# A change to a kernel

A Trainium2 kernel in raw Bass. Each change is traced through the code before it is run; then its result is given, and at the end why.

## The inputs

From the reference program:

~~~python
kernel_name = 'mk_gnn_resnorm_d2_gnn_r32_51dab5'
~~~

The reference program's inputs, by name, type and shape:

~~~text
x: float32 [96, 1024]
src: int32 [3072]
dst: int32 [3072]
edge_type_5: int32 [3072]
edge_type_8: int32 [3072]
L0_gnn_edge_type_weights: float32 [4]
L0_gnn_wq: float32 [1024, 1024]
L0_gnn_bq: float32 [1024]
L0_gnn_wk: float32 [1024, 1024]
L0_gnn_bk: float32 [1024]
L0_gnn_wv: float32 [1024, 1024]
L0_gnn_bv: float32 [1024]
L0_gnn_wiq: float32 [1024, 1024]
L0_gnn_biq: float32 [1024]
L0_gnn_wik: float32 [1024, 1024]
L0_gnn_bik: float32 [1024]
L0_gnn_wiv: float32 [1024, 1024]
L0_gnn_biv: float32 [1024]
L0_gnn_wo: float32 [1024, 1024]
L0_gnn_bo: float32 [1024]
L1_gnn_weight: float32 [8, 1024, 1024]
L1_gnn_root: float32 [1024, 1024]
L1_gnn_bias: float32 [1024]
L1_gnn_w_gate: float32 [2048, 1024]
L1_gnn_b_gate: float32 [1024]
~~~

## The kernel

This version passes the check below. Parts that the changes do not touch are left out, as marked.

~~~python
from contextlib import ExitStack
import concourse.bass as bass
from concourse import mybir
NODES = 96
EDGES = 3072
FEATURES = 1024
HEADS = 16
HEAD_DIM = FEATURES // HEADS
RELATIONS = 8
CLASSES = 4
P = 128
CHUNKS = FEATURES // P
BANK = 512
HALVES = FEATURES // BANK
QUARTERS = 4
CHUNKS_PER_QUARTER = CHUNKS // QUARTERS
QUARTER = CHUNKS_PER_QUARTER * FEATURES
MATRICES = 18
RAW_SLOTS = 2 * QUARTERS
SPLIT_SLOTS = 4
PLAIN = (0, 4)
MIXED = 7
EDGE_CHUNKS = EDGES // P
SPAN = CHUNKS * NODES
K, Q, K2, Q2, V, V2, OUT, ROOT, REL0 = range(9)
GATE_X, GATE_U = MATRICES - 2, MATRICES - 1
HEADS_PER_GROUP = 4
# ... lines 28 to 41 left out
def gnn_block(nc, weights, xT, x, edge_rows, edge_pair, type_weights, bias_T, bias_rows, out):
# ... lines 43 to 46 left out
    GROUP = HEADS_PER_GROUP * NODES
    with ExitStack() as ctx:
        def sb(name, shape, dt):
            return ctx.enter_context(nc.sbuf_tensor(name, shape, dt))
        def sem(name):
            return ctx.enter_context(nc.semaphore(name))
        raw = sb("raw", [P, RAW_SLOTS, QUARTER], f32)
        high = sb("high", [P, SPLIT_SLOTS, FEATURES], f32r)
        low = sb("low", [P, SPLIT_SLOTS, FEATURES], f32r)
        full_op = [sb(f"full_op{s}", [P, SPAN], f32) for s in range(3)]
# ... lines 57 to 61 left out
        src_hot = area[:, 8832:9984].bitcast(bf16)
# ... lines 63 to 68 left out
        means = area[:, 0:RELATIONS * SPAN]
        tanh_u = area[0:NODES, 6144:7168]
        tanh_less_x = area[0:NODES, 7168:8192]
        twice_x1 = area[0:NODES, 8192:9216]
        adj = area[0:NODES, 9216:9984]
        natural = sb("natural", [NODES, FEATURES], f32)
        resid = sb("resid", [NODES, FEATURES], f32)
        x1 = sb("x1", [NODES, FEATURES], f32)
# ... lines 77 to 92 left out
        index = sb("index", [P, CLASSES * NODES], i16)
# ... lines 94 to 96 left out
        edge_c = sb("edge_c", [P, 4, EDGE_CHUNKS], f32)
# ... lines 98 to 112 left out
        bias_of = sb("bias_of", [NODES, NODES], f32)
        degree = sb("degree", [NODES, RELATIONS], f32)
        degree_inv = sb("degree_inv", [NODES, RELATIONS], f32)
        mask = sb("mask", [NODES, NODES], f32)
# ... lines 117 to 126 stand in the diff
        TR = 4
        U = 4
        X1_T = 2
        SCORE_BANKS = [6, 2, 3, 7]
        PV_BANKS = [4, 5, 2, 3]
# ... lines 132 to 138 stand in the diff
        split_free = sem("split_free")
        high_ready = sem("high_ready")
        low_ready = sem("low_ready")
        full_ready = sem("full_ready")
# ... lines 143 to 151 left out
        first_in = sem("first_in")
        v_natural = sem("v_natural")
        v_transposed, v_full, v_high = sem("v_transposed"), sem("v_full"), sem("v_high")
        attn_full, attn_high = sem("attn_full"), sem("attn_high")
        opened_ready = sem("opened_ready")
        rows_clear = sem("rows_clear")
# ... lines 158 to 163 stand in the diff
        kind_a, kind_e, kind_l = sem("kind_a"), sem("kind_e"), sem("kind_l")
        scores_ready = sem("scores_ready")
        max_ready = sem("max_ready")
# ... lines 167 to 173 left out
        degree_ready, diag_ready, inverse_ready = sem("degree_ready"), sem("diag_ready"), sem("inverse_ready")
        adj_ready, adj_high_ready, adj_low_ready = sem("adj_ready"), sem("adj_high_ready"), sem("adj_low_ready")
        resid_ready = sem("resid_ready")
# ... lines 177 to 186 stand in the diff
        HALF_COLS = [slice(half * BANK, (half + 1) * BANK) for half in range(HALVES)]
        def arrivals(matrix):
            return 16 * (matrix // 2 + 1)
        def used(matrix):
            return SPLIT_SLOTS + splits_before(matrix + 1)
        def split_chunks(matrix):
            todo = [c for c in range(CHUNKS) if c not in plain_chunks(matrix)]
            return [(n, c, matrix % 2 * QUARTERS + c // CHUNKS_PER_QUARTER, c % CHUNKS_PER_QUARTER * FEATURES,
                     (splits_before(matrix) + n) % SPLIT_SLOTS) for n, c in enumerate(todo)]
        block = ctx.enter_context(nc.Block())
        @block.sync
        def _(sp):
            sp.dma_start(full_op[X_OP][:, :], xT).then_inc(xT_in, 16)
            sp.dma_start(raw[:, 0, 0:FEATURES], weights[0, :, 0:FEATURES]).then_inc(first_in, 16)
            sp.dma_start(raw[:, 0, FEATURES:QUARTER], weights[0, :, FEATURES:QUARTER]).then_inc(raw_in[0], 16)
            for slot in range(1, RAW_SLOTS):
                sp.dma_start(raw[:, slot, :], weights[slot, :, :]).then_inc(raw_in[slot], 16)
                if slot == 2:
                    sp.dma_start(biases[:, :, :], bias_T).then_inc(biases_in, 16)
            sp.dma_start(resid[:, :], x).then_inc(x_in, 16)
            sp.wait_ge(rows_clear, 1)
            for r in range(3):
                sp.dma_start(rows[32 * r:32 * r + 1, :], bias_rows[r:r + 1, :]).then_inc(rows_in, 16)
            def load_pair(before, trip, step):
                for slot in range(RAW_SLOTS):
                    parity, quarter = divmod(slot, QUARTERS)
                    matrix, last = before + parity, quarter * CHUNKS_PER_QUARTER + CHUNKS_PER_QUARTER - 1
                    made = splits_before(matrix) + sum(c not in plain_chunks(matrix) for c in range(last + 1))
                    if any(c // CHUNKS_PER_QUARTER == quarter for c in plain_chunks(matrix)):
                        sp.wait_ge(split_free, trip * step + (SPLIT_SLOTS + made))
                    else:
                        sp.wait_ge(low_ready, trip * step + made)
                    src = weights[(before + 2) * QUARTERS + slot:, :, :][bass.ds(trip * RAW_SLOTS, 1), :, :]
                    sp.dma_start(raw[:, slot, :], src.rearrange("a p n -> (a p) n")).then_inc(raw_in[slot], 16)
            with sp.Fori(0, 3) as trip:
                load_pair(K, trip, 2 * splits(K))
# ... lines 223 to 231 stand in the diff
            nc.gpsimd.memset(ident[:, :], 0.0).then_inc(split_free, SPLIT_SLOTS)
            nc.gpsimd.memset(not_later[:, :, :], BIG_KEY).then_inc(consts, 1)
            pool.wait_ge(consts, 1)
# ... lines 235 to 255 left out
        def _(act):
# ... lines 257 to 260 left out
            def split_high(matrix, ns, trip=None):
                for n, chunk, slot, at, ring in [x for x in split_chunks(matrix) if x[0] in ns]:
                    loads, taken = arrivals(matrix), splits_before(matrix) + n + 1
                    if trip is not None:
                        loads, taken = trip * 16 + loads, trip * (2 * CHUNKS) + taken
                    act.wait_ge(raw_in[slot], loads)
                    act.wait_ge(split_free, taken)
                    nc.scalar.copy(high[:, ring, :], raw[:, slot, at:at + FEATURES]).then_inc(high_ready, 1)
            def copy_natural(matrix, bank, before):
                act.wait_ge(split_free, used(matrix))
                if before:
                    act.wait_ge(transposed, before)
                nc.scalar.copy(natural[:, :].rearrange("n (b f) -> n b f", b=HALVES),
                               psum[0:NODES, bank:bank + 2, :]).then_inc(natural_ready, 1)
# ... lines 275 to 287 left out
            nc.scalar.activation(kind_exp[:, :], kind_abs[:, :], ACT.Exp, scale=-1.0).then_inc(kind_e, 1)
            act.wait_ge(kind_e, 1)
            act.wait_ge(consts, CONST_ALL)
            nc.scalar.activation(kind_log[:, :], kind_exp[:, :], ACT.Ln,
                                 bias=ones[0:NODES, 0:1]).then_inc(kind_l, 1)
# ... lines 293 to 300 left out
            def exponentials(group):
                act.wait_ge(max_ready, group + 1)
                for h in range(group * HEADS_PER_GROUP, (group + 1) * HEADS_PER_GROUP):
                    cols = slice(h * NODES, (h + 1) * NODES)
                    last = nc.scalar.activation(probs[:, cols], probs[:, cols], ACT.Exp,
                                                bias=neg_max[:, h:h + 1], accum_out=exp_sum[:, h:h + 1])
                last.then_inc(exp_ready, 1)
            def copy_probs_T(group):
                act.wait_ge(probs_T_ready, group + 1)
                nc.scalar.copy(probs_T[:, group * GROUP:(group + 1) * GROUP],
                               psum[0:NODES, SCORE_BANKS[group], 0:GROUP]).then_inc(probs_T_copied, 1)
            def high_half(s, half, full, made):
                cols = slice(half * GROUP, (half + 1) * GROUP)
                act.wait_ge(full, half + 1)
                nc.scalar.copy(high_op[s][:, cols], full_op[s][:, cols]).then_inc(made, 1)
# ... lines 316 to 319 left out
            nc.scalar.copy(rows_high, rows[:, :]).then_inc(rows_high_ready, 1)
# ... lines 321 to 325 left out
            for half, cols in enumerate(HALF_COLS):
                nc.scalar.copy(natural[:, cols], psum[0:NODES, half, :]).then_inc(v_natural, 1)
            exponentials(1)
            high_half(X_OP, 0, v_full, v_high)
            high_half(X_OP, 1, v_full, v_high)
# ... lines 331 to 337 stand in the diff
            split_high(V2, range(5, 6))
            split_high(OUT, range(1))
            copy_probs_T(2)
            act.wait_ge(split_free, used(V2))
            nc.scalar.copy(v2.rearrange("n (b f) -> n b f", b=HALVES),
                           psum[0:NODES, 0:2, :]).then_inc(v2_ready, 1)
            copy_probs_T(3)
# ... lines 345 to 351 stand in the diff
            act.wait_ge(opened_ready, 3)
            for half, cols in enumerate(HALF_COLS):
                act.wait_ge(x1_ready, half + 1)
                nc.scalar.copy(x1_high[:, cols], x1[:, cols]).then_inc(x1_high_ready, 1)
            high_from_psum(X_OP, 0, 5)
            high_from_psum(X_OP, 1, 6)
            split_high(ROOT, range(3, 5))
# ... lines 359 to 374 stand in the diff
                split_high(REL0, range(1, CHUNKS), trip)
                split_high(REL0 + 1, range(1), trip)
                mean_operand(1, trip * 2 + 1, trip * (2 * CHUNKS) + used(REL0 - 1))
                split_high(REL0 + 1, range(1, CHUNKS), trip)
            split_high(GATE_X, range(3))
            act.wait_ge(v_transposed, HALVES)
# ... lines 381 to 385 left out
            split_high(GATE_X, range(7, CHUNKS))
            split_high(GATE_U, range(2))
            nc.scalar.preload_act_table(ACT.Tanh)
            split_high(GATE_U, range(2, CHUNKS))
            nc.scalar.activation(tanh_u.rearrange("n (b f) -> n b f", b=HALVES), psum[0:NODES, U:U + 2, :],
                                 ACT.Tanh).then_inc(tanh_ready, 1)
# ... lines 392 to 397 stand in the diff
            def step(instruction):
                steps[0] += 1
                instruction.then_inc(dve_step, 1)
            def split_low(matrix, ns, trip=None):
                for n, chunk, slot, at, ring in [x for x in split_chunks(matrix) if x[0] in ns]:
                    made = splits_before(matrix) + n + 1
                    if trip is not None:
                        made = trip * (2 * CHUNKS) + made
                    dve.wait_ge(high_ready, made)
                    nc.vector.tensor_tensor(low[:, ring, :], raw[:, slot, at:at + FEATURES],
                                            high[:, ring, :].bitcast(f32), ALU.subtract).then_inc(low_ready, 1)
            def low_operand(s, n):
                dve.wait_ge(high_op_ready, n)
                nc.vector.tensor_tensor(low_op[s][:, :], full_op[s][:, :], high_op[s][:, :].bitcast(f32),
                                        ALU.subtract).then_inc(op_ready[s], 1)
            def low_from_psum(s, half, n):
                cols = slice(half * GROUP, (half + 1) * GROUP)
                dve.wait_ge(high_op_ready, n)
                nc.vector.tensor_tensor(low_op[s][:, cols], psum[:, X1_T + half, 0:GROUP],
                                        high_op[s][:, cols].bitcast(f32), ALU.subtract).then_inc(op_ready[s], 1)
            def biased_operand(s, n):
                dve.wait_ge(transposed, n + 1)
                nc.vector.tensor_tensor(
# ... lines 421 to 423 left out
                    .broadcast_to([P, 2, CHUNKS // 2, NODES]), ALU.add).then_inc(full_ready, 1)
# ... lines 425 to 429 left out
            nc.vector.scalar_tensor_tensor(kind_abs[:, :], kind[:, :], -1.0, kind[:, :],
                                           ALU.mult, ALU.max).then_inc(kind_a, 1)
# ... lines 432 to 440 left out
            dve.wait_ge(dve_step, steps[0])
            step(nc.vector.scalar_tensor_tensor(tmp_b[:, :], type5_c, CLASSES - 1.0, tmp_a[:, :], ALU.add, ALU.add))
            step(nc.vector.tensor_scalar(count_w[:, :], count_at[:, :], PACK - 1.0, 1.0, ALU.mult, ALU.add))
            dve.wait_ge(dve_step, steps[0])
            step(nc.vector.tensor_tensor(digit[:, :], tmp_b[:, :], powers[:, :].bitcast(bf16), ALU.mult))
            step(nc.vector.scalar_tensor_tensor(tmp_a[:, :], count_at[:, :], -4.0, type8_c, ALU.mult, ALU.add))
            dve.wait_ge(dve_step, steps[0])
            step(nc.vector.scalar_tensor_tensor(count_at[:, :], tmp_a[:, :], float(NODES), dst_c, ALU.mult, ALU.add))
            def nearest_later(banks):
                for n in banks:
                    dve.wait_ge(keys_ready, n + 1)
# ... lines 452 to 458 stand in the diff
            dve.wait_ge(kind_l, 1)
            step(nc.vector.scalar_tensor_tensor(kind_bias[:, :], kind[:, :], 0.0, kind_log[:, :], ALU.max, ALU.add))
            nearest_later(range(3, 6))
            dve.wait_ge(keys_used, EDGE_CHUNKS // 4)
            dve.wait_ge(dve_step, steps[0])
            step(nc.vector.scalar_tensor_tensor(mask_w[:, :], nearest[:, :], 0.0, digit[:, :], ALU.is_gt, ALU.mult))
            dve.wait_ge(dve_step, steps[0])
# ... lines 466 to 477 stand in the diff
            def count_hots(first, count):
                with dve.Fori(0, count // HOT_STEP) as i:
                    for chunk in (i * HOT_STEP + (first + n) for n in range(HOT_STEP)):
                        nc.vector.tensor_scalar(count_hot[:, bass.ds(chunk * GROUP, GROUP)], index[:, :],
# ... lines 482 to 493 stand in the diff
            split_low(K2, range(2, 4))
# ... lines 495 to 511 stand in the diff
            dve.wait_ge(history_read, 1)
            step(nc.vector.tensor_scalar(mask[:, :], history[:, :], 0.0, NO_EDGE, ALU.is_equal, ALU.mult))
            step(nc.vector.tensor_scalar(last_kind[:, :], history[:, :].bitcast(i32), KIND_BITS, None,
                                         ALU.bitwise_and))
            dve.wait_ge(dve_step, steps[0])
            for k in range(CLASSES):
                step(nc.vector.tensor_scalar(by_kind[:, k, :], last_kind[:, :], float(k << KIND_SHIFT),
                                             kind_bias[:, k:k + 1], ALU.is_equal, ALU.mult))
            dve.wait_ge(dve_step, steps[0])
            step(nc.vector.tensor_reduce(bias_of[:, :], by_kind[:, :, :].rearrange("s k d -> s d k"),
                                         axis=AX.X, op=ALU.add))
            dve.wait_ge(dve_step, steps[0])
# ... lines 524 to 528 left out
            def masked_scores(group):
                dve.wait_ge(scores_ready, group + 1)
                dve.wait_ge(dve_step, steps[0])
# ... lines 532 to 536 left out
                dve.wait_ge(dve_step, steps[0])
                nc.vector.tensor_reduce(group_cols(neg_max, group), head_view(group), axis=AX.X, op=ALU.max,
                                        negate=True).then_inc(max_ready, 1)
            def normalise(group):
                dve.wait_ge(exp_ready, group + 1)
                step(nc.vector.reciprocal(group_cols(exp_inv, group), group_cols(exp_sum, group)))
                dve.wait_ge(dve_step, steps[0])
                nc.vector.tensor_tensor(
                    head_view(group), head_view(group),
                    group_cols(exp_inv, group).unsqueeze(2).broadcast_to([NODES, HEADS_PER_GROUP, NODES]),
                    ALU.mult).then_inc(probs_ready, 1)
            def low_half(s, half, made):
                cols = slice(half * GROUP, (half + 1) * GROUP)
                dve.wait_ge(made, half + 1)
                nc.vector.tensor_tensor(low_op[s][:, cols], full_op[s][:, cols],
                                        high_op[s][:, cols].bitcast(f32), ALU.subtract).then_inc(op_ready[s], 1)
# ... lines 553 to 559 stand in the diff
            split_low(V2, range(1))
            normalise(0)
            split_low(V2, range(1, 2))
            for half in range(HALVES):
                dve.wait_ge(v_transposed, half + 1)
                nc.vector.tensor_tensor(
# ... lines 566 to 568 left out
                    .broadcast_to([P, CHUNKS // 2, NODES]), ALU.add).then_inc(v_full, 1)
# ... lines 570 to 576 left out
            nc.vector.tensor_tensor(rows_low, rows[:, :], rows_high.bitcast(f32),
                                    ALU.subtract).then_inc(rows_low_ready, 1)
# ... lines 579 to 583 left out
            for i in range(GROUPS):
                dve.wait_ge(pv_ready, i + 1)
                both = psum[:, PV_BANKS[i], 0:4 * NODES].rearrange("p (k h d) -> p k h d", k=2, h=2)
                into = full_op[0][:, :].rearrange("p (k d) -> p k d", k=CHUNKS)
                for h in range(2):
                    part = slice(h * HEAD_DIM, (h + 1) * HEAD_DIM)
                    last = nc.vector.tensor_tensor(
                        into[part, 2 * i:2 * i + 2, :], both[part, :, h, :],
                        biases[part, V2, 2 * i:2 * i + 2].unsqueeze(2).broadcast_to([HEAD_DIM, 2, NODES]), ALU.add)
                if i % 2:
                    last.then_inc(attn_full, 1)
                if i == 2:
                    low_half(0, 0, attn_high)
# ... lines 597 to 603 stand in the diff
            dve.wait_ge(split_free, used(OUT))
            for half, cols in enumerate(HALF_COLS):
                nc.vector.tensor_tensor(resid[:, cols], psum[0:NODES, half, :], resid[:, cols],
# ... lines 607 to 615 stand in the diff
            dve.wait_ge(dve_step, steps[0])
            for cols in HALF_COLS:
                nc.vector.tensor_scalar(x1[:, cols], resid[:, cols], moments[:, 0, 0:1], rstd[:, 0:1],
                                        ALU.subtract, ALU.mult).then_inc(x1_ready, 1)
# ... lines 620 to 625 left out
            dve.wait_ge(dve_step, steps[0])
            step(nc.vector.tensor_scalar(counts[:, GROUP:2 * GROUP], hi_count[:, :], ROUND, ROUND, ALU.add, ALU.subtract))
            dve.wait_ge(dve_step, steps[0])
            nc.vector.scalar_tensor_tensor(counts[:, 0:GROUP], counts_f[:, GROUP:2 * GROUP], -PACK, packed,
                                           ALU.mult, ALU.add).then_inc(counts_ready, 1)
            for half, cols in enumerate(HALF_COLS):
                dve.wait_ge(x1_high_ready, half + 1)
                nc.vector.tensor_tensor(x1_low[:, cols], x1[:, cols], x1_high[:, cols].bitcast(f32),
                                        ALU.subtract).then_inc(x1_low_ready, 1)
# ... lines 635 to 637 left out
            dve.wait_ge(dve_step, steps[0])
            step(nc.vector.reciprocal(degree_inv[:, :], degree[:, :]))
            dve.wait_ge(dve_step, steps[0])
            nc.vector.tensor_tensor(degree_diag.rearrange("d (r n) -> d r n", r=RELATIONS),
                                    ident[0:NODES, 0:NODES].unsqueeze(1).broadcast_to([NODES, RELATIONS, NODES]),
# ... lines 643 to 648 stand in the diff
                cols = slice(half * GROUP, (half + 1) * GROUP)
                last = nc.vector.tensor_tensor(adj[:, cols], psum[0:NODES, bank, 0:GROUP], counts_f[:, cols], ALU.mult)
            last.then_inc(adj_ready, 1)
            dve.wait_ge(adj_ready, 1)
# ... lines 653 to 677 stand in the diff
                split_low(REL0, range(1, CHUNKS), trip)
                split_low(REL0 + 1, range(1), trip)
                mean_low_operand(1, trip * 2 + 1, trip * 2 + 7)
                split_low(REL0 + 1, range(1, CHUNKS), trip)
            split_low(GATE_X, range(6))
            low_from_psum(0, 0, 14)
            split_low(GATE_X, range(6, 7))
            low_from_psum(0, 1, 15)
            split_low(GATE_X, range(7, CHUNKS))
            split_low(GATE_U, range(CHUNKS))
            dve.wait_ge(tanh_ready, 1)
            step(nc.vector.tensor_tensor(tanh_less_x, tanh_u, x1[:, :], ALU.subtract))
            for half, cols in enumerate(HALF_COLS):
                dve.wait_ge(dve_step, steps[0])
                dve.wait_ge(z_ready, half + 1)
                step(nc.vector.tensor_tensor(resid[:, cols], psum[0:NODES, half, :], tanh_less_x[:, cols], ALU.mult))
# ... lines 694 to 749 stand in the diff
                    b, at = divmod(k, CHUNKS // 2)
                    last = nc.tensor.transpose(psum[:, bank + b, at * NODES:(at + 1) * NODES],
                                               source[:, k * P:(k + 1) * P], ident[0:NODES, 0:NODES])
                return last
            def transpose_product(n):
# ... lines 755 to 757 left out
                else:
                    pe.wait_ge(keys_used, EDGE_CHUNKS // 4)
                transposes(TR, natural).then_inc(transposed, 1)
            def open_with_bias(acc, row):
                at = 32 * row
                for b in range(HALVES):
                    cols = slice(b * BANK, (b + 1) * BANK)
                    add(psum[0:NODES, acc + b, :], ones_r[at:at + 1, :], rows_high[at:at + 1, cols], start=True)
                    last = add(psum[0:NODES, acc + b, :], ones_r[at:at + 1, :], rows_low[at:at + 1, cols])
                last.then_inc(opened_ready, 1)
            def transpose_edges():
                pe.wait_ge(consts, CONST_IDENT)
                pe.wait_ge(edge_f_ready, 1)
                nc.tensor.transpose(psum[:, 6, 0:4 * EDGE_CHUNKS], edge_f[:, :],
                                    ident[0:4 * EDGE_CHUNKS, 0:4 * EDGE_CHUNKS]).then_inc(edges_T, 1)
            def key_differences(banks):
# ... lines 774 to 776 left out
                for bank in banks:
                    into = psum[:, KEY_BANKS[bank], :]
                    add(into, key_w[:, :], pair_b[:, bank * BANK:(bank + 1) * BANK], start=True)
                    for j in range(4):
                        edges = slice(bank * BANK + j * P, bank * BANK + (j + 1) * P)
                        add(into[:, j * P:(j + 1) * P], pair_b[:, edges], neg_key_w[:, :])
# ... lines 783 to 788 stand in the diff
                    last = add(psum[0:NODES, 6, 0:NODES], src_hot[:, nodes], mask_hot[:, nodes],
                               start=c == 0, stop=c == EDGE_CHUNKS - 1)
                last.then_inc(history_ready, 1)
            def count_edges(chunks):
                pe.wait_ge(count_hot_ready, chunks[-1] + 1)
                for c in chunks:
                    last = add(psum[0:NODES, 6, 0:GROUP], src_hot[:, c * NODES:(c + 1) * NODES],
                               count_hot[:, c * GROUP:(c + 1) * GROUP], start=c == 0, stop=c == EDGE_CHUNKS - 1)
                return last
            def sum_degrees():
                pe.wait_ge(counts_ready, 1)
                for r in range(RELATIONS):
                    last = add(psum[0:NODES, DEGREE_BANK, 2 * r:2 * r + 2], counts[:, r * NODES:(r + 1) * NODES],
                               ones_r[:, 0:2], start=True, stop=True)
                last.then_inc(degree_ready, 1)
            def spread_inverses():
                pe.wait_ge(diag_ready, 1)
                for half, bank in enumerate(INVERSE_BANKS):
                    last = add(psum[0:NODES, bank, 0:GROUP], ones[0:NODES, 0:NODES],
                               degree_diag[:, half * GROUP:(half + 1) * GROUP], start=True, stop=True)
                last.then_inc(inverse_ready, 1)
            def scores(groups):
                for group in groups:
                    if SCORE_BANKS[group] == 6:
                        pe.wait_ge(history_read, 1)
                    part = slice(group % 2 * HEAD_DIM, (group % 2 + 1) * HEAD_DIM)
                    for j in range(HEADS_PER_GROUP):
                        chunk, at = group // 2 * HEADS_PER_GROUP + j, j * NODES
                        nodes = slice(chunk * NODES, (chunk + 1) * NODES)
                        last = add(psum[0:NODES, SCORE_BANKS[group], at:at + NODES], full_op[1][part, nodes],
                                   full_op[0][part, nodes], start=True, stop=True)
                    last.then_inc(scores_ready, 1)
            def transpose_probs(groups):
                for group in groups:
                    pe.wait_ge(probs_ready, group + 1)
                    for j in range(HEADS_PER_GROUP):
                        at = j * NODES
                        last = nc.tensor.transpose(psum[0:NODES, SCORE_BANKS[group], at:at + NODES],
                                                   probs[:, group * GROUP + at:group * GROUP + at + NODES],
                                                   ident[0:NODES, 0:NODES])
                    last.then_inc(probs_T_ready, 1)
            pe.wait_ge(xT_in, 16)
            product(K, X_OP, 0, before={1: lambda: pe.wait_ge(op_ready[X_OP], 1)},
                    between={2: transpose_edges, 4: lambda: key_differences(range(3)),
# ... lines 833 to 835 left out
            product(K2, 0, 0, before={0: lambda: pe.wait_ge(full_ready, K + 1), 1: lambda: pe.wait_ge(op_ready[0], 1)},
                    between={2: lambda: transpose_product(Q)})
            product(Q2, 1, 2, before={0: lambda: pe.wait_ge(full_ready, Q + 1), 1: lambda: pe.wait_ge(op_ready[1], 1)},
                    between={2: lambda: transpose_product(K2)})
# ... lines 840 to 848 left out
            product(V2, X_OP, 0,
                    before={0: lambda: pe.wait_ge(v_full, 1), 1: lambda: pe.wait_ge(op_ready[X_OP], 2),
                            4: lambda: pe.wait_ge(op_ready[X_OP], 3)},
                    between={4: lambda: transpose_probs([1]), 6: lambda: transpose_probs([2])})
# ... lines 853 to 858 left out
            for i in range(GROUPS):
                for k in range(2):
                    chunk = 2 * i + k
                    last = add(psum[:, PV_BANKS[i], k * 2 * NODES:(k + 1) * 2 * NODES],
# ... lines 863 to 865 left out
                last.then_inc(pv_ready, 1)
            pe.wait_ge(rows_low_ready, 1)
            open_with_bias(0, 0)
            product(OUT, 0, 0, opened=True,
                    before={0: lambda: pe.wait_ge(attn_full, 1), 1: lambda: pe.wait_ge(op_ready[0], 2),
# ... lines 871 to 873 left out
            pe.wait_ge(resid_ready, HALVES)
            open_with_bias(0, 2)
            for half in range(HALVES):
                pe.wait_ge(x1_ready, half + 1)
                transposes(X1_T, x1, range(half * CHUNKS // 2, (half + 1) * CHUNKS // 2)).then_inc(transposed, 1)
            count_edges(range(17, EDGE_CHUNKS)).then_inc(counts_packed, 1)
            def sum_means(ks):
                for k in ks:
                    pe.wait_ge(x1_low_ready, 1 + k // (CHUNKS // 2))
                    pe.wait_ge(adj_low_ready, 1)
# ... lines 884 to 894 stand in the diff
                        last = add(into, x1_high[:, chunk], adj_low[:, cols], stop=True)
                    last.then_inc(mean_sum, 1)
            product(ROOT, X_OP, U, opened=True, ends=False,
                    before={0: lambda: pe.wait_ge(op_ready[X_OP], 4), 4: lambda: pe.wait_ge(op_ready[X_OP], 5)},
                    between={0: sum_degrees, 2: spread_inverses, 4: lambda: sum_means(range(CHUNKS))})
            with pe.Fori(0, RELATIONS // 2) as trip:
                pe.wait_ge(op_ready[0], trip + 4)
                product(REL0, 0, U, opened=True, trip=trip)
# ... lines 903 to 910 stand in the diff
            product(GATE_U, 0, 0, opened=True,
                    before={0: lambda: pe.wait_ge(op_ready[0], 8), 4: lambda: pe.wait_ge(op_ready[0], 9)},
                    by_half=CHUNKS - 3)
def kernel(x, src, dst, edge_type_5, edge_type_8, L0_gnn_edge_type_weights, L0_gnn_wq, L0_gnn_bq, L0_gnn_wk,
           L0_gnn_bk, L0_gnn_wv, L0_gnn_bv, L0_gnn_wiq, L0_gnn_biq, L0_gnn_wik, L0_gnn_bik, L0_gnn_wiv,
           L0_gnn_biv, L0_gnn_wo, L0_gnn_bo, L1_gnn_weight, L1_gnn_root, L1_gnn_bias, L1_gnn_w_gate,
           L1_gnn_b_gate):
    import numpy as np
    import concourse.bacc as bacc
# ... lines 920 to 950 left out
~~~

## The check

Each version is built for the chip and then run in the instruction-level simulator with its race detector on. The run must end, and the outputs must be finite and agree with the reference within bounds. A version can fail by a data race, a semaphore race, a deadlock, NaN or inf, wrong values, a read of memory that it has not written, or a refusal by the build. The simulator fills memory that was never written with NaN and refuses most reads of bytes that still belong to an earlier tile.

## Change 1, to the kernel above

~~~diff
--- before.py
+++ after.py
@@ -117,10 +117,12 @@
         neg_max = sb("neg_max", [NODES, HEADS], f32)
         exp_sum = sb("exp_sum", [NODES, HEADS], f32)
         exp_inv = sb("exp_inv", [NODES, HEADS], f32)
-        stats = sb("stats", [NODES, 2, HALVES, 6], f32)
+        stats = sb("stats", [NODES, HALVES, 6], f32)
+        z_stats = sb("z_stats", [NODES, HALVES, 6], f32)
         moments = sb("moments", [NODES, 2, 2], f32)
         std = sb("std", [NODES, 2], f32)
         rstd = sb("rstd", [NODES, 2], f32)
+        shift = sb("shift", [NODES, 1], f32)
         eps = sb("eps", [NODES, 1], f32)
         psum = ctx.enter_context(nc.psum_tensor("psum", [P, 8, BANK], f32))
         ACC = [0, 2]
@@ -132,7 +134,7 @@
         KEY_BANKS = [2, 3, 4, 5, 7, 6]
         DEGREE_BANK = 7
         INVERSE_BANKS = [7, 6]
-        MEAN_BANKS = [(6, 7), (2, 3)]
+        MEAN_BANKS = [6, 2]
         def span(t):
             return psum[:, t:t + 2, 0:SPAN // 2]
         raw_in = [sem(f"raw_in{n}") for n in range(RAW_SLOTS)]
@@ -158,6 +160,7 @@
         rows_high_ready, rows_low_ready = sem("rows_high_ready"), sem("rows_low_ready")
         keys_ready = sem("keys_ready")
         keys_used = sem("keys_used")
+        src_hot_ready = sem("src_hot_ready")
         mask_hot_ready = sem("mask_hot_ready")
         count_hot_ready = sem("count_hot_ready")
         history_ready, history_read = sem("history_ready"), sem("history_read")
@@ -177,10 +180,11 @@
         var_ready, std_ready = sem("var_ready"), sem("std_ready")
         x1_ready, x1_high_ready, x1_low_ready = sem("x1_ready"), sem("x1_high_ready"), sem("x1_low_ready")
         mean_sum = sem("mean_sum")
-        mean_out = [sem("mean_out_scalar"), sem("mean_out_vector")]
+        mean_out = sem("mean_out")
         tanh_ready = sem("tanh_ready")
         z_ready = sem("z_ready")
-        out_ready = sem("out_ready")
+        shift_ready = sem("shift_ready")
+        out_ready = [sem("out_ready_vector"), sem("out_ready_scalar")]
         out_done = sem("out_done")
         dve_step = sem("dve_step")
         X_OP = 2
@@ -223,9 +227,8 @@
             load_pair(OUT, 0, 0)
             with sp.Fori(0, 4) as trip:
                 load_pair(REL0, trip, 2 * splits(REL0))
-            for half in range(HALVES):
-                sp.wait_ge(out_ready, half + 1)
-                sp.dma_start(out[:, HALF_COLS[half]], resid[:, HALF_COLS[half]]).then_inc(out_done, 16)
+            sp.wait_ge(out_ready[0], 1)
+            sp.dma_start(out[:, HALF_COLS[0]], resid[:, HALF_COLS[0]]).then_inc(out_done, 16)
             sp.wait_ge(out_done, 16 * HALVES)
         @block.gpsimd
         def _(pool):
@@ -331,7 +334,6 @@
             split_high(V2, range(3, 4))
             exponentials(2)
             exponentials(3)
-            nc.scalar.preload_act_table(ACT.Sqrt)
             split_high(V2, range(4, 5))
             copy_probs_T(0)
             copy_probs_T(1)
@@ -345,7 +347,9 @@
             split_high(OUT, range(1, 3))
             high_half(0, 0, attn_full, attn_high)
             high_half(0, 1, attn_full, attn_high)
-            split_high(OUT, range(3, 6))
+            split_high(OUT, range(3, 4))
+            nc.scalar.preload_act_table(ACT.Sqrt)
+            split_high(OUT, range(4, 6))
             split_high(ROOT, range(3))
             act.wait_ge(var_ready, 1)
             nc.scalar.activation(std[:, 0:1], moments[:, 0, 1:2], ACT.Sqrt, bias=eps[:, :]).then_inc(std_ready, 1)
@@ -359,16 +363,15 @@
             act.wait_ge(adj_ready, 1)
             nc.scalar.copy(adj_high[:, :], adj).then_inc(adj_high_ready, 1)
             split_high(ROOT, range(5, CHUNKS))
-            means_v = means.rearrange("p (r k d) -> p r k d", r=RELATIONS, k=CHUNKS)
+            means_v = means.rearrange("p (b r k d) -> p b r k d", b=2, r=RELATIONS // 2, k=CHUNKS)
             for k in range(CHUNKS):
                 act.wait_ge(mean_sum, k + 1)
-                nc.scalar.copy(means_v[:, 0:4, k, :], psum[:, MEAN_BANKS[k % 2][0], 0:GROUP].rearrange(
-                    "p (r d) -> p r d", r=4)).then_inc(mean_out[0], 1)
+                nc.scalar.copy(means_v[:, :, :, k, :], span(MEAN_BANKS[k % 2]).rearrange(
+                    "p b (r d) -> p b r d", r=RELATIONS // 2)).then_inc(mean_out, 1)
             def mean_operand(s, relation, free):
+                act.wait_ge(mean_out, CHUNKS)
                 act.wait_ge(split_free, free)
                 nc.scalar.copy(high_op[s][:, :], means[:, bass.ds(relation * SPAN, SPAN)]).then_inc(high_op_ready, 1)
-            act.wait_ge(mean_out[1], CHUNKS)
-            act.wait_ge(mean_out[0], CHUNKS)
             with act.Fori(0, RELATIONS // 2) as trip:
                 split_high(REL0, range(1), trip)
                 mean_operand(0, trip * 2, trip * (2 * CHUNKS) + used(REL0 - 2))
@@ -392,6 +395,11 @@
             nc.scalar.preload_act_table(ACT.Sqrt)
             act.wait_ge(var_ready, 2)
             nc.scalar.activation(std[:, 1:2], moments[:, 1, 1:2], ACT.Sqrt, bias=eps[:, :]).then_inc(std_ready, 1)
+            act.wait_ge(shift_ready, 1)
+            nc.scalar.activation(resid[:, HALF_COLS[1]], resid[:, HALF_COLS[1]], ACT.Identity,
+                                 bias=shift[:, :], scale=rstd[:, 1:2]).then_inc(out_ready[1], 1)
+            act.wait_ge(out_ready[1], 1)
+            act.dma_start(out[:, HALF_COLS[1]], resid[:, HALF_COLS[1]]).then_inc(out_done, 16)
         @block.vector
         def _(dve):
             steps = [0]
@@ -452,7 +460,16 @@
                     nc.vector.tensor_reduce(nearest[:, 4 * n:4 * n + 4],
                                             psum[:, KEY_BANKS[n], :].rearrange("p (c j) -> p c j", c=4),
                                             axis=AX.X, op=ALU.min, apply_absolute_value=True).then_inc(keys_used, 1)
+            def src_hots(chunks):
+                n = len(chunks)
+                last = nc.vector.tensor_tensor(
+                    src_hot[:, chunks[0] * NODES:(chunks[-1] + 1) * NODES].rearrange("p (c s) -> p c s", c=n),
+                    index[:, 0:NODES].unsqueeze(1).broadcast_to([P, n, NODES]),
+                    edge_c[:, 0, chunks[0]:chunks[-1] + 1].unsqueeze(2).broadcast_to([P, n, NODES]), ALU.is_equal)
+                last.then_inc(src_hot_ready, 1)
+            src_hots(range(EDGE_CHUNKS // 2))
             split_low(K, range(4, 5))
+            src_hots(range(EDGE_CHUNKS // 2, EDGE_CHUNKS))
             nearest_later(range(3))
             split_low(K, range(5, 6))
             split_low(Q, range(1))
@@ -466,12 +483,10 @@
             dve.wait_ge(biases_in, 16)
             def column(t, chunk):
                 return t[:, bass.ds(chunk, 1)]
-            HOT_STEP = 3
+            HOT_STEP = 6
             def mask_hots(first, count):
                 with dve.Fori(0, count // HOT_STEP) as i:
                     for chunk in (i * HOT_STEP + (first + n) for n in range(HOT_STEP)):
-                        nc.vector.tensor_scalar(src_hot[:, bass.ds(chunk * NODES, NODES)], index[:, 0:NODES],
-                                                edge_c[:, 0, bass.ds(chunk, 1)], None, ALU.is_equal)
                         nc.vector.tensor_scalar(mask_hot[:, bass.ds(chunk * NODES, NODES)], index[:, 0:NODES],
                                                 edge_c[:, 1, bass.ds(chunk, 1)], column(mask_w, chunk),
                                                 ALU.is_equal, ALU.mult).then_inc(mask_hot_ready, 1)
@@ -482,12 +497,11 @@
                                                 column(count_at, chunk), column(count_w, chunk), ALU.is_equal,
                                                 ALU.mult).then_inc(count_hot_ready, 1)
             split_low(Q, range(1, 2))
-            mask_hots(0, 3)
+            mask_hots(0, 6)
             split_low(Q, range(2, 4))
             biased_operand(0, K)
             split_low(Q, range(4, 5))
             low_operand(0, 2)
-            mask_hots(3, 3)
             split_low(Q, range(5, 6))
             split_low(K2, range(2))
             mask_hots(6, 6)
@@ -495,17 +509,15 @@
             biased_operand(1, Q)
             split_low(K2, range(4, 5))
             low_operand(1, 3)
-            mask_hots(12, 3)
             split_low(K2, range(5, 6))
             split_low(Q2, range(2))
-            mask_hots(15, 9)
+            mask_hots(12, 12)
             split_low(Q2, range(2, 4))
             biased_operand(0, K2)
             split_low(Q2, range(4, 5))
-            count_hots(0, 3)
             split_low(Q2, range(5, 6))
             split_low(V, range(2))
-            count_hots(3, 9)
+            count_hots(0, 6)
             dve.wait_ge(history_ready, 1)
             nc.vector.scalar_tensor_tensor(history[:, :], ident[0:NODES, 0:NODES], 7.0 / 16.0,
                                            psum[0:NODES, 6, 0:NODES], ALU.mult, ALU.max).then_inc(history_read, 1)
@@ -553,7 +565,7 @@
             split_low(V, range(2, 4))
             biased_operand(1, Q2)
             split_low(V, range(4, 5))
-            count_hots(12, 6)
+            count_hots(6, 6)
             masked_scores(0)
             split_low(V, range(5, 6))
             masked_scores(1)
@@ -597,7 +609,7 @@
                     split_low(OUT, range(1, 2))
             low_half(0, 1, attn_high)
             split_low(OUT, range(2, 4))
-            count_hots(18, 6)
+            count_hots(12, 12)
             split_low(OUT, range(4, 6))
             split_low(ROOT, range(3))
             dve.wait_ge(x_in, 16)
@@ -607,9 +619,9 @@
                                         ALU.add).then_inc(resid_ready, 1)
             for half, cols in enumerate(HALF_COLS):
                 dve.wait_ge(resid_ready, half + 1)
-                step(nc.vector.bn_stats(stats[:, 0, half, :], resid[:, cols]))
-            dve.wait_ge(dve_step, steps[0])
-            nc.vector.bn_aggr(moments[:, 0, :], stats[:, 0, :, :].rearrange("p b s -> p (b s)")).then_inc(var_ready, 1)
+                step(nc.vector.bn_stats(stats[:, half, :], resid[:, cols]))
+            dve.wait_ge(dve_step, steps[0])
+            nc.vector.bn_aggr(moments[:, 0, :], stats[:, :, :].rearrange("p b s -> p (b s)")).then_inc(var_ready, 1)
             dve.wait_ge(std_ready, 1)
             step(nc.vector.reciprocal(rstd[:, 0:1], std[:, 0:1]))
             dve.wait_ge(var_ready, 1)
@@ -643,6 +655,7 @@
                                     degree_inv[:, :].unsqueeze(2).broadcast_to([NODES, RELATIONS, NODES]),
                                     ALU.mult).then_inc(diag_ready, 1)
             split_low(ROOT, range(3, 5))
+            step(nc.vector.tensor_scalar(twice_x1, x1[:, :], 2.0, None, ALU.mult))
             dve.wait_ge(counts_ready, 1)
             dve.wait_ge(inverse_ready, 1)
             for half, bank in enumerate(INVERSE_BANKS):
@@ -653,25 +666,12 @@
             dve.wait_ge(adj_high_ready, 1)
             nc.vector.tensor_tensor(adj_low[:, :], adj, adj_high[:, :].bitcast(f32),
                                     ALU.subtract).then_inc(adj_low_ready, 1)
-            means_v = means.rearrange("p (r k d) -> p r k d", r=RELATIONS, k=CHUNKS)
-            def copy_means(ks):
-                for k in ks:
-                    dve.wait_ge(mean_sum, k + 1)
-                    nc.vector.tensor_copy(means_v[:, 4:8, k, :], psum[:, MEAN_BANKS[k % 2][1], 0:GROUP].rearrange(
-                        "p (r d) -> p r d", r=4)).then_inc(mean_out[1], 1)
-            split_low(ROOT, range(5, 6))
-            copy_means(range(2))
-            split_low(ROOT, range(6, 7))
-            copy_means(range(2, 4))
-            split_low(ROOT, range(7, 8))
-            step(nc.vector.tensor_scalar(twice_x1, x1[:, :], 2.0, None, ALU.mult))
-            copy_means(range(4, CHUNKS))
+            split_low(ROOT, range(5, CHUNKS))
             def mean_low_operand(s, relation, n):
+                dve.wait_ge(mean_out, CHUNKS)
                 dve.wait_ge(high_op_ready, n)
                 nc.vector.tensor_tensor(low_op[s][:, :], means[:, bass.ds(relation * SPAN, SPAN)],
                                         high_op[s][:, :].bitcast(f32), ALU.subtract).then_inc(op_ready[s], 1)
-            dve.wait_ge(mean_out[0], CHUNKS)
-            dve.wait_ge(mean_out[1], CHUNKS)
             with dve.Fori(0, RELATIONS // 2) as trip:
                 split_low(REL0, range(1), trip)
                 mean_low_operand(0, trip * 2, trip * 2 + 6)
@@ -694,56 +694,55 @@
                 dve.wait_ge(dve_step, steps[0])
                 step(nc.vector.tensor_tensor(resid[:, cols], resid[:, cols], twice_x1[:, cols], ALU.add))
                 dve.wait_ge(dve_step, steps[0])
-                step(nc.vector.bn_stats(stats[:, 1, half, :], resid[:, cols]))
-            dve.wait_ge(dve_step, steps[0])
-            nc.vector.bn_aggr(moments[:, 1, :], stats[:, 1, :, :].rearrange("p b s -> p (b s)")).then_inc(var_ready, 1)
+                step(nc.vector.bn_stats(z_stats[:, half, :], resid[:, cols]))
+            dve.wait_ge(dve_step, steps[0])
+            nc.vector.bn_aggr(moments[:, 1, :], z_stats[:, :, :].rearrange("p b s -> p (b s)")).then_inc(var_ready, 1)
+            dve.wait_ge(var_ready, 2)
             dve.wait_ge(std_ready, 2)
             step(nc.vector.reciprocal(rstd[:, 1:2], std[:, 1:2]))
-            dve.wait_ge(var_ready, 2)
-            dve.wait_ge(dve_step, steps[0])
-            for cols in HALF_COLS:
-                nc.vector.tensor_scalar(resid[:, cols], resid[:, cols], moments[:, 1, 0:1], rstd[:, 1:2],
-                                        ALU.subtract, ALU.mult).then_inc(out_ready, 1)
+            dve.wait_ge(dve_step, steps[0])
+            nc.vector.scalar_tensor_tensor(shift[:, :], moments[:, 1, 0:1], -1.0, rstd[:, 1:2],
+                                           ALU.mult, ALU.mult).then_inc(shift_ready, 1)
+            nc.vector.tensor_scalar(resid[:, HALF_COLS[0]], resid[:, HALF_COLS[0]], moments[:, 1, 0:1],
+                                    rstd[:, 1:2], ALU.subtract, ALU.mult).then_inc(out_ready[0], 1)
         @block.tensor
         def _(pe):
             def add(into, lhsT, rhs, start=False, stop=False):
                 return nc.tensor.matmul(into, lhsT, rhs, start=start, stop=stop, skip_group_check=True)
             def product(matrix, s, acc, opened=False, ends=True, trip=None, before={}, between={}, by_half=CHUNKS):
                 split = {c: (n, ring) for n, c, _, _, ring in split_chunks(matrix)}
-                order = [(c, b) for c in range(by_half) for b in range(HALVES)]
-                order += [(c, b) for b in range(HALVES) for c in range(by_half, CHUNKS)]
-                for c, b in order:
+                order = [(c, part) for c in range(by_half) for part in HALF_COLS]
+                order += [(c, part) for part in HALF_COLS for c in range(by_half, CHUNKS)]
+                for c, part in order:
+                    into = psum[0:NODES, acc + part.start // BANK, :]
+                    opens, closes = part.start == 0, part.stop == FEATURES
                     nodes = slice(c * NODES, (c + 1) * NODES)
                     first, final = c == 0 and not opened, c == CHUNKS - 1 and ends
-                    if b == 0 and c in before:
+                    if opens and c in before:
                         before[c]()
                     if c not in split:
-                        slot, k = matrix % 2 * QUARTERS + c // CHUNKS_PER_QUARTER, c % CHUNKS_PER_QUARTER
-                        if b == 0:
-                            if matrix == K and c == 0:
-                                pe.wait_ge(first_in, 16)
-                            else:
-                                pe.wait_ge(raw_in[slot], arrivals(matrix))
-                        at = k * FEATURES + b * BANK
-                        add(psum[0:NODES, acc + b, :], full_op[s][:, nodes], raw[:, slot, at:at + BANK],
-                            start=first)
+                        slot, at = matrix % 2 * QUARTERS + c // CHUNKS_PER_QUARTER, c % CHUNKS_PER_QUARTER * FEATURES
+                        if opens and matrix == K and c == 0:
+                            pe.wait_ge(first_in, 16)
+                        elif opens:
+                            pe.wait_ge(raw_in[slot], arrivals(matrix))
+                        add(into, full_op[s][:, nodes], raw[:, slot, at + part.start:at + part.stop], start=first)
                     else:
                         n, ring = split[c]
                         made = splits_before(matrix) + n + 1
                         if trip is not None:
                             made = trip * (2 * CHUNKS) + made
-                        if b == 0:
+                        if opens:
                             pe.wait_ge(low_ready, made)
                         for lhsT, rhs in ((high_op, high), (low_op, high), (high_op, low)):
-                            last = add(psum[0:NODES, acc + b, :], lhsT[s][:, nodes],
-                                       rhs[:, ring, b * BANK:(b + 1) * BANK],
+                            last = add(into, lhsT[s][:, nodes], rhs[:, ring, part],
                                        start=first and lhsT is high_op and rhs is high,
                                        stop=final and rhs is low)
                         if matrix == GATE_U and final:
                             last.then_inc(z_ready, 1)
-                        elif b == 1:
+                        elif closes:
                             last.then_inc(split_free, 1)
-                    if b == 1 and c in between:
+                    if closes and c in between:
                         between[c]()
             def transposes(bank, source, ks=range(CHUNKS)):
                 for k in ks:
@@ -783,6 +782,7 @@
                     add(into, ident_b[:, :], not_later[:, :, :].rearrange("p c j -> p (c j)"),
                         stop=True).then_inc(keys_ready, 1)
             def cell_histories():
+                pe.wait_ge(src_hot_ready, 2)
                 pe.wait_ge(mask_hot_ready, EDGE_CHUNKS)
                 for c in range(EDGE_CHUNKS):
                     nodes = slice(c * NODES, (c + 1) * NODES)
@@ -884,11 +884,10 @@
                     if k == 1:
                         pe.wait_ge(op_ready[X_OP], 5)
                     if k >= 2:
-                        pe.wait_ge(mean_out[0], k - 1)
-                        pe.wait_ge(mean_out[1], k - 1)
+                        pe.wait_ge(mean_out, k - 1)
                     for half in range(2):
                         cols = slice(half * GROUP, (half + 1) * GROUP)
-                        into = psum[:, MEAN_BANKS[k % 2][half], 0:GROUP]
+                        into = psum[:, MEAN_BANKS[k % 2] + half, 0:GROUP]
                         chunk = slice(k * P, (k + 1) * P)
                         add(into, x1_high[:, chunk], adj_high[:, cols], start=True)
                         add(into, x1_low[:, chunk], adj_high[:, cols])
@@ -903,8 +902,7 @@
                 pe.wait_ge(op_ready[1], trip + 2)
                 product(REL0 + 1, 1, U, opened=True, trip=trip)
             def transpose_u():
-                pe.wait_ge(mean_out[0], CHUNKS)
-                pe.wait_ge(mean_out[1], CHUNKS)
+                pe.wait_ge(mean_out, CHUNKS)
                 pe.wait_ge(natural_ready, 5)
                 transposes(X1_T, natural).then_inc(transposed, 1)
             product(GATE_X, X_OP, 0, opened=True, ends=False, between={2: transpose_u})
~~~

### Trace

1. Hunks in order.
- `stats` becomes [96,2,6]; `z_stats` and `shift` [96,1] are new.
- `MEAN_BANKS = [6, 2]`, base banks.
- New semaphores `src_hot_ready`, `shift_ready`; one `mean_out`; two `out_ready`.
- SP stores half 0 only.
- The Sqrt preload moves later.
- ACT copies both mean banks; the `mean_out` wait moves into `mean_operand`.
- ACT normalises and stores half 1.
- `src_hots` builds `src_hot` early from `index` and `edge_c`.
- `HOT_STEP = 6`; `mask_hots` and `count_hots` calls are regrouped.
- First norm uses the new `stats`.
- The `twice_x1` write moves earlier.
- `copy_means` is removed with its waits.
- The DVE tail writes `shift` and half 0.
- `product` is rewritten over `part`.
- `cell_histories`, `sum_means` and `transpose_u` get new waits.

2. Does `product` compute the same? `part.start // BANK` is 0 or 1, the old `b`. `opens` is `b == 0`, `closes` is `b == 1`. `at + part.start` equals `k * FEATURES + b * BANK`. The increments of `split_free` and `z_ready` fall at the same places.

3. `mask_hots` coverage: (0,6), (6,6), (12,12) give chunks 0 to 23 and 24 increments, matching `pe.wait_ge(mask_hot_ready, EDGE_CHUNKS)`. With step 6 the loops run 1, 1 and 2 trips; the last trip of (12,12) covers 18 to 23. All calls stay before `dve.wait_ge(history_ready, 1)`.

4. `count_hots` coverage: (0,6), (6,6), (12,12), again 24. Old progress: 12 before the `history_ready` wait, 18 before `masked_scores(0)`, 24 after `split_low(OUT, range(2, 4))`. New progress at those points: 6, 12, 24. Can PE block on a count that DVE only reaches after something PE owes? `count_edges` waits for `chunks[-1] + 1`. The last call is `count_edges(range(17, EDGE_CHUNKS))`, so earlier calls cover chunks 0 to 16, and one needs `count_hot_ready >= 17`. In the new order 17 arrives only with `count_hots(12, 12)`.

5. What must PE have done before DVE reaches `count_hots(12, 12)`? DVE passes `dve.wait_ge(pv_ready, i + 1)` for all groups, then `split_low(OUT, range(2, 4))`, which waits on `high_ready`, which waits on `split_free`. With 4 ring slots, ACT's split n=3 of OUT needs `taken = splits_before(OUT) + 4`, and `used(V2)` is `4 + splits_before(OUT)`. So PE must have finished V2 and the PV loop, nothing of OUT. A call needing 17 placed before the PV loop would deadlock; placed at or after `product(OUT, ...)` it would not. Those calls sit in left-out lines (840 to 848, 853 to 858, 871 to 873). The banks bound them: `count_edges` accumulates in bank 6, and `SCORE_BANKS[0]` is 6, written by `scores` and `transpose_probs` and read until `copy_probs_T(0)`. An accumulation opened with `start=c == 0` must begin after that, late in V2. This leaves lines 853 to 858 and 871 to 873; the first place stays an open risk, since 18 was available there before and 12 is now.

6. `src_hots`: who writes the inputs before the read? The calls stand where `nearest_later` is defined, after the printed steps that read `type5_c`, `type8_c`, `dst_c`, with `dve_step` waits between them. `edge_c[:, 0, ...]` is read first at this point. The writer of `edge_c` is in left-out lines 425 to 440. `index[:, 0:NODES]` was first read on DVE in `mask_hots`, after line 465; it is now read before `split_low(K, range(4, 5))`. Its writer and the DVE wait on `consts` are left out. Between the new and the old place the printed DVE waits are `high_ready`, `keys_ready`, `kind_l`, `keys_used`, `dve_step`, `biases_in`. `kind_l` follows `act.wait_ge(consts, CONST_ALL)`, so the old place was covered through it. The new place precedes `dve.wait_ge(kind_l, 1)` and every `keys_ready` wait. It has `high_ready` for K n=4; whether ACT issues that split after its `CONST_ALL` wait depends on lines 275 to 300, left out. The printed lines show neither a closing wait nor a fault.

7. `src_hot` to PE: 2 increments, `pe.wait_ge(src_hot_ready, 2)` in `cell_histories`; `count_edges` comes later on PE. Shapes: 12 chunks × 96, out [128,12,96] bf16, both inputs SBUF from partition 0. `is_equal` on values below 96 is exact in fp32.

8. Means. `span(6)` is banks 6 and 7, columns 0:384; `span(2)` banks 2 and 3. PE writes `MEAN_BANKS[k % 2] + half`: the same banks as before. `means_v[:, :, :, k, :]` has offset b·3072 + r·768 + k·96, so relation 4b+r sits at (4b+r)·768, as `mean_operand` reads it. Three free dims, four with the partition. k=0 waits `mean_sum >= 1`; PE at k=2 waits `mean_out >= 1` before reusing 6 and 7; at k=7 it waits for 6, the copy of k=5 from banks 2 and 3. Both banks are now freed by one increment.

9. Deadlock around `sum_means`? It runs after ROOT chunk 4. ACT does `split_high(ROOT, range(5, CHUNKS))` before the copies; n=7 needs n=3 consumed. The ACT order is unchanged, and chunk 3 is consumed before the hook at chunk 4 if ROOT is fully split, as eight splits show. DVE's `split_low(ROOT, range(5, CHUNKS))` needs only `high_ready`. The removed `mean_out` waits return in `mean_operand` and `mean_low_operand` with the constant 8, before each read of `means`.

10. `twice_x1`, area columns 8192:9216, is now written after `split_low(ROOT, range(3, 5))`. `src_hot` spans 8832:9984, so 8832:9216 overlap. The last reader of `src_hot` is `count_edges(range(17, EDGE_CHUNKS)).then_inc(counts_packed, 1)`. DVE has by then formed `counts` from `packed` (`counts_ready`), and waited for degrees, which PE sums after that `count_edges`; `degree_inv` needs them before `diag_ready`. The matmul reads are complete. The read of `x1` follows `dve.wait_ge(x1_high_ready, half + 1)`, which follows `x1_ready`. `adj` starts at 9216, disjoint. Other tenants of these columns (lines 57 to 68) are left out. The extra `step` only moves; `steps[0]` is counted at trace time.

11. Tail. `shift` reads `moments[:, 1, 0:1]` after `dve.wait_ge(var_ready, 2)` and `rstd[:, 1:2]` after the `dve_step` wait. ACT waits `shift_ready >= 1`, which covers `rstd` and the `bn_stats` reads of `resid`, completed before `var_ready` reached 2. ACT computes `rstd·x + shift` = (x − mean)·rstd on columns 512:1024 while DVE writes 0:512; both only read `rstd`. The Trainium skill, "ScalarE: Activation LUTs", states that scale and bias may be per-partition operands and that identity is in every table set.

12. Stores. `act.wait_ge(out_ready[1], 1)` precedes the ACT DMA; SP waits `out_ready[0]`. Two DMAs add 16 each to `out_done`, and the only wait is for 32, met only by both. `stats` and `z_stats` are separate, each [96,12] flattened. The Sqrt preload still precedes the Sqrt, after the last `exponentials`. Three more semaphores net and under 100 bytes of SBUF are small.

13. Weighing. The riskiest access traced is the early `twice_x1` write over `src_hot`, closed by the counts and degree chain after `counts_packed`. Two risks rest on left-out lines: a deadlock if a `count_edges` call needing more than 12 precedes the PV loop, and a race on `index` or `edge_c` in `src_hots`. Neither is shown by the printed code, so the forecast is a pass.

Verdict before the run: it passes the check (chance of passing: 62 in 100).

### Result

The version passed the check.

## Why change 1 passed

A near version failed with a data race:

~~~text
PsumBankConflict: PSUM bank conflict (core 0): DVE READ(psum) and the earlier PE WRITE(psum) both use PSUM bank 1, partitions 0-31, and nothing orders them: the earlier instruction is PE instruction #1068 and engine DVE is only synchronized with PE instructions through #1059.
Prior Instruction I-2425 :  PE Matmult out=[dt.float32@psum_set+768:[[4096, 96], [1, 256]]] in=[dt.float32r@low_set+1792:[[4096, 128], [1, 256]], dt.float32r@high_op0_set+672:[[768, 128], [1, 96]]] start_tensor_calc=False stop_tensor_calc=True tile_size=(128, 128) tile_position=(0, 0)  update:S[z_ready]++1
[cut]
~~~

From that version to this one (the hunks that bear on the fault; 3 others are left out):

~~~diff
--- before.py
+++ after.py
@@ -190,5 +189,4 @@
         dve_step = sem("dve_step")
         X_OP = 2
-        Z_PARTS = [slice(0, BANK), slice(BANK, BANK + STATS_COLS), slice(BANK + STATS_COLS, FEATURES)]
         HALF_COLS = [slice(half * BANK, (half + 1) * BANK) for half in range(HALVES)]
         def arrivals(matrix):
@@ -690,15 +688,12 @@
             dve.wait_ge(tanh_ready, 1)
             step(nc.vector.tensor_tensor(tanh_less_x, tanh_u, x1[:, :], ALU.subtract))
-            for n, cols in enumerate(Z_PARTS):
+            for half, cols in enumerate(HALF_COLS):
                 dve.wait_ge(dve_step, steps[0])
-                dve.wait_ge(z_ready, n + 1)
-                bank, at = divmod(cols.start, BANK)
-                step(nc.vector.tensor_tensor(resid[:, cols], psum[0:NODES, bank, at:at + cols.stop - cols.start],
-                                             tanh_less_x[:, cols], ALU.mult))
+                dve.wait_ge(z_ready, half + 1)
+                step(nc.vector.tensor_tensor(resid[:, cols], psum[0:NODES, half, :], tanh_less_x[:, cols], ALU.mult))
                 dve.wait_ge(dve_step, steps[0])
                 step(nc.vector.tensor_tensor(resid[:, cols], resid[:, cols], twice_x1[:, cols], ALU.add))
                 dve.wait_ge(dve_step, steps[0])
-                for q in range(cols.start // STATS_COLS, cols.stop // STATS_COLS):
-                    step(nc.vector.bn_stats(z_stats[:, q, :], resid[:, q * STATS_COLS:(q + 1) * STATS_COLS]))
+                step(nc.vector.bn_stats(z_stats[:, half, :], resid[:, cols]))
             dve.wait_ge(dve_step, steps[0])
             nc.vector.bn_aggr(moments[:, 1, :], z_stats[:, :, :].rearrange("p b s -> p (b s)")).then_inc(var_ready, 1)
@@ -715,11 +710,10 @@
             def add(into, lhsT, rhs, start=False, stop=False):
                 return nc.tensor.matmul(into, lhsT, rhs, start=start, stop=stop, skip_group_check=True)
-            def product(matrix, s, acc, opened=False, ends=True, trip=None, before={}, between={}, by_part=CHUNKS):
+            def product(matrix, s, acc, opened=False, ends=True, trip=None, before={}, between={}, by_half=CHUNKS):
                 split = {c: (n, ring) for n, c, _, _, ring in split_chunks(matrix)}
-                order = [(c, part) for c in range(by_part) for part in HALF_COLS]
-                order += [(c, part) for part in Z_PARTS for c in range(by_part, CHUNKS)]
+                order = [(c, part) for c in range(by_half) for part in HALF_COLS]
+                order += [(c, part) for part in HALF_COLS for c in range(by_half, CHUNKS)]
                 for c, part in order:
-                    bank, first_col = divmod(part.start, BANK)
-                    into = psum[0:NODES, acc + bank, first_col:first_col + part.stop - part.start]
+                    into = psum[0:NODES, acc + part.start // BANK, :]
                     opens, closes = part.start == 0, part.stop == FEATURES
                     nodes = slice(c * NODES, (c + 1) * NODES)
~~~

The place most easily broken is the end of `product(GATE_U, 0, 0, ...)`, where DVE reads one PSUM bank while PE still accumulates. The rule comes from the Trainium skill, "PSUM — Partial Sum Buffer": two engines on one bank × quadrant collide even on disjoint columns.

The rewritten `product` keeps each part a whole bank: `order += [(c, part) for part in HALF_COLS ...]` and `into = psum[0:NODES, acc + part.start // BANK, :]`. `z_ready` therefore rises once per finished bank. After `dve.wait_ge(z_ready, half + 1)` passes at 1, DVE reads bank 0 and PE writes only bank 1. At 2, this product is done.

The near version used `Z_PARTS`, with 512:768 and 768:1024 both in bank 1. At `z_ready >= 2` DVE could read columns 0:256 of bank 1 while PE wrote 256:512. The message fits: the matmul writes `psum_set+768`, 256 columns, reads `high_op0_set+672` (chunk 7 × 96) and increments `z_ready`. The gap from #1059 to #1068 is 9, which fits chunks 5 to 7 × 3 matmuls, the third part. The printed message gives no columns for the DVE read, but the diff fixes it as the read of the second part: the first part lies in bank 0, and the third waits for `z_ready >= 3`, which this matmul raises.

The pass holds for the simulator; the chip is not run.

The trace in hindsight. Step 2 decided it: `part.start // BANK` equals the old `b`, and `z_ready` rises at the same places. It did not follow the DVE read behind `z_ready`, and step 13 ranked the `twice_x1` write as the riskiest access instead.

Step 12 is false in "Three more semaphores net": `src_hot_ready`, `shift_ready` and a second `out_ready` add three, the merged `mean_out` removes one, so the net is two.

Step 6 is false in "It has `high_ready` for K n=4" for the first `src_hots` call, which stands before `split_low(K, range(4, 5))`; only the second call follows that wait. Steps 5 and 6 rested on left-out lines, and step 5 guessed where the `count_edges` calls stand. Step 10 assumed a DVE wait on `degree_ready` that is not printed. The result settles both open doubts for the simulator: no deadlock on `count_hot_ready`, no race on `index` or `edge_c`.

To carry over. When a change reorders or subdivides the matmuls that signal a PSUM reader early, map each signalled part to its bank and check that no matmul issued after the signal, and not ordered after the read, writes the bank × quadrant that the reader then touches; disjoint columns do not protect it.
